# Query/key projection and rotary embedding of the next head group moved into the tail of the current group, with probability transposes alternating between two PSUM tensors

A Trainium2 kernel in raw Bass, reviewed for correctness before it was run.

## The reference

~~~python
import numpy as np
import jax
import jax.numpy as jnp
def _softmax(x, axis=-1):
    return jax.nn.softmax(x, axis=axis)
def _gelu(x):
    return jax.nn.gelu(x, approximate=True)
def _silu(x):
    return jax.nn.silu(x)
def _sigmoid(x):
    return jax.nn.sigmoid(x)
def _layernorm(x, axis=-1, eps=1e-05):
    m = jnp.mean(x, axis=axis, keepdims=True)
    v = jnp.var(x, axis=axis, keepdims=True)
    return (x - m) / jnp.sqrt(v + eps)
def _scatter_add(tgt, idx, src, axis=0):
    return tgt.at[idx].add(src)
def _segment_sum(src, seg, n):
    return jax.ops.segment_sum(src, seg, n)
kernel_name = 'mk_sandwich_d2_jaxref_r8_7dfe58'
def setup_inputs(seed: int=0):
    np.random.seed(seed)
    _w = jnp.asarray
    def _L0_attn_setup():
        import jax, jax.numpy as jnp
        import numpy as np
        H = 32
        HKV = 8
        D = 512
        HD = D // H
        S = 128
        MASK_OUT = 0.9
        MIN_REMAIN = 128
        THETA = 10000.0
        def rope_tables(seq_len, hd):
            inv_freq = 1.0 / THETA ** (jnp.arange(0, hd, 2, dtype=jnp.float32) / hd)
            t = jnp.arange(seq_len, dtype=jnp.float32)
            freqs = jnp.outer(t, inv_freq)
            emb = jnp.concatenate([freqs, freqs], axis=-1)
            return (jnp.cos(emb), jnp.sin(emb))
        def rotate_half(x):
            x1, x2 = jnp.split(x, 2, axis=-1)
            return jnp.concatenate([-x2, x1], axis=-1)
        def apply_rope(x, cos, sin):
            return x * cos + rotate_half(x) * sin
        key = jax.random.key(seed)
        k0, k1, k2, k3, k4 = jax.random.split(key, 5)
        hidden_states = jax.random.normal(k0, (1, S, D), jnp.float32)
        Wq = jax.random.normal(k1, (D, D), jnp.float32) * 0.02
        Wk = jax.random.normal(k2, (HKV * HD, D), jnp.float32) * 0.02
        Wv = jax.random.normal(k3, (HKV * HD, D), jnp.float32) * 0.02
        Wo = jax.random.normal(k4, (D, D), jnp.float32) * 0.02
        return {'hidden_states': hidden_states, 'Wq': Wq, 'Wk': Wk, 'Wv': Wv, 'Wo': Wo}
    _L0_attn_in = _L0_attn_setup()
    def _L0_ffn_setup():
        import jax, jax.numpy as jnp
        import numpy as np
        GROUP_SIZE = 128
        def dequantize(imatrix, scales, zeros, group_size, out_dtype):
            rs = jnp.repeat(scales, group_size, axis=0)
            rz = jnp.repeat(zeros, group_size, axis=0)
            return ((imatrix.astype(rs.dtype) - rz.astype(rs.dtype)) * rs).astype(out_dtype)
        key = jax.random.key(seed)
        ks = jax.random.split(key, 10)
        H, I, G = (512, 1792, GROUP_SIZE)
        B, S = (4, 256)
        x = jax.random.normal(ks[0], (B, S, H), dtype=jnp.float32)
        gate_w = jax.random.randint(ks[1], (H, I), 0, 16, dtype=jnp.int32)
        gate_z = jax.random.randint(ks[2], (H // G, I), 0, 16, dtype=jnp.int32)
        gate_s = jax.random.uniform(ks[3], (H // G, I), dtype=jnp.float32) * 0.01
        up_w = jax.random.randint(ks[4], (H, I), 0, 16, dtype=jnp.int32)
        up_z = jax.random.randint(ks[5], (H // G, I), 0, 16, dtype=jnp.int32)
        up_s = jax.random.uniform(ks[6], (H // G, I), dtype=jnp.float32) * 0.01
        down_w = jax.random.randint(ks[7], (I, H), 0, 16, dtype=jnp.int32)
        down_z = jax.random.randint(ks[8], (I // G, H), 0, 16, dtype=jnp.int32)
        down_s = jax.random.uniform(ks[9], (I // G, H), dtype=jnp.float32) * 0.01
        return {'x': x, 'gate_w': gate_w, 'gate_z': gate_z, 'gate_s': gate_s, 'up_w': up_w, 'up_z': up_z, 'up_s': up_s, 'down_w': down_w, 'down_z': down_z, 'down_s': down_s}
    _L0_ffn_in = _L0_ffn_setup()
    def _L1_attn_setup():
        import jax, jax.numpy as jnp
        import numpy as np
        B, S, HID = (2, 256, 512)
        H, P, N, G, K = (128, 64, 128, 8, 4)
        INTER = H * P
        CONV_DIM = INTER + 2 * G * N
        CHUNK = 128
        EPS = 1e-05
        DT_MIN, DT_MAX = (0.0, 100.0)
        def _segsum(a):
            c = a.shape[-1]
            s = jnp.cumsum(a, axis=-1)
            diff = s[..., :, None] - s[..., None, :]
            mask = jnp.tril(jnp.ones((c, c), dtype=bool))
            return jnp.where(mask, diff, -jnp.inf)
        key = jax.random.key(seed)
        ks = jax.random.split(key, 4)
        proj = INTER + CONV_DIM + H
        return {'x': jax.random.normal(ks[0], (B, S, HID), jnp.float32), 'in_proj_w': jax.random.normal(ks[1], (proj, HID), jnp.float32) * 0.02, 'conv_w': jax.random.normal(ks[2], (CONV_DIM, 1, K), jnp.float32) * 0.2, 'conv_b': jnp.zeros((CONV_DIM,), jnp.float32), 'dt_bias': jnp.ones((H,), jnp.float32), 'A_log': jnp.log(jnp.arange(1, H + 1, dtype=jnp.float32)), 'D': jnp.ones((H,), jnp.float32), 'norm_w': jnp.ones((INTER,), jnp.float32), 'out_proj_w': jax.random.normal(ks[3], (HID, INTER), jnp.float32) * 0.02}
    _L1_attn_in = _L1_attn_setup()
    def _L1_ffn_setup():
        import jax, jax.numpy as jnp
        import numpy as np
        D_MODEL = 512
        D_FF = 1376
        key = jax.random.key(seed)
        k1, k2, k3, k4 = jax.random.split(key, 4)
        x = jax.random.normal(k1, (2, 256, D_MODEL), dtype=jnp.float32)
        W_gate = jax.random.normal(k2, (D_FF, D_MODEL), dtype=jnp.float32) * D_MODEL ** (-0.5)
        W_up = jax.random.normal(k3, (D_FF, D_MODEL), dtype=jnp.float32) * D_MODEL ** (-0.5)
        W_down = jax.random.normal(k4, (D_MODEL, D_FF), dtype=jnp.float32) * D_FF ** (-0.5)
        return {'x': x, 'W_gate': W_gate, 'W_up': W_up, 'W_down': W_down}
    _L1_ffn_in = _L1_ffn_setup()
    _d = {'L0_attn_hidden_states': _L0_attn_in['hidden_states'], 'L0_attn_Wq': _L0_attn_in['Wq'], 'L0_attn_Wk': _L0_attn_in['Wk'], 'L0_attn_Wv': _L0_attn_in['Wv'], 'L0_attn_Wo': _L0_attn_in['Wo'], 'L0_ffn_gate_w': _L0_ffn_in['gate_w'], 'L0_ffn_gate_z': _L0_ffn_in['gate_z'], 'L0_ffn_gate_s': _L0_ffn_in['gate_s'], 'L0_ffn_up_w': _L0_ffn_in['up_w'], 'L0_ffn_up_z': _L0_ffn_in['up_z'], 'L0_ffn_up_s': _L0_ffn_in['up_s'], 'L0_ffn_down_w': _L0_ffn_in['down_w'], 'L0_ffn_down_z': _L0_ffn_in['down_z'], 'L0_ffn_down_s': _L0_ffn_in['down_s'], 'L1_attn_in_proj_w': _L1_attn_in['in_proj_w'], 'L1_attn_conv_w': _L1_attn_in['conv_w'], 'L1_attn_conv_b': _L1_attn_in['conv_b'], 'L1_attn_dt_bias': _L1_attn_in['dt_bias'], 'L1_attn_A_log': _L1_attn_in['A_log'], 'L1_attn_D': _L1_attn_in['D'], 'L1_attn_norm_w': _L1_attn_in['norm_w'], 'L1_attn_out_proj_w': _L1_attn_in['out_proj_w'], 'L1_ffn_W_gate': _L1_ffn_in['W_gate'], 'L1_ffn_W_up': _L1_ffn_in['W_up'], 'L1_ffn_W_down': _L1_ffn_in['W_down']}
    _x0 = _d['L0_attn_hidden_states']
    _d['L0_attn_hidden_states'] = jax.random.normal(jax.random.fold_in(jax.random.key(seed), 1), (1, 1024, 512), dtype=_x0.dtype)
    del _x0
    return _d
def reference(L0_attn_hidden_states, L0_attn_Wq, L0_attn_Wk, L0_attn_Wv, L0_attn_Wo, L0_ffn_gate_w, L0_ffn_gate_z, L0_ffn_gate_s, L0_ffn_up_w, L0_ffn_up_z, L0_ffn_up_s, L0_ffn_down_w, L0_ffn_down_z, L0_ffn_down_s, L1_attn_in_proj_w, L1_attn_conv_w, L1_attn_conv_b, L1_attn_dt_bias, L1_attn_A_log, L1_attn_D, L1_attn_norm_w, L1_attn_out_proj_w, L1_ffn_W_gate, L1_ffn_W_up, L1_ffn_W_down):
    def _L0_attn_ref(hidden_states, Wq, Wk, Wv, Wo):
        import jax, jax.numpy as jnp
        import numpy as np
        H = 32
        HKV = 8
        D = 512
        HD = D // H
        S = 128
        MASK_OUT = 0.9
        MIN_REMAIN = 128
        THETA = 10000.0
        def rope_tables(seq_len, hd):
            inv_freq = 1.0 / THETA ** (jnp.arange(0, hd, 2, dtype=jnp.float32) / hd)
            t = jnp.arange(seq_len, dtype=jnp.float32)
            freqs = jnp.outer(t, inv_freq)
            emb = jnp.concatenate([freqs, freqs], axis=-1)
            return (jnp.cos(emb), jnp.sin(emb))
        def rotate_half(x):
            x1, x2 = jnp.split(x, 2, axis=-1)
            return jnp.concatenate([-x2, x1], axis=-1)
        def apply_rope(x, cos, sin):
            return x * cos + rotate_half(x) * sin
        B, Sq, Dm = hidden_states.shape
        dtype = hidden_states.dtype
        neg = jnp.finfo(dtype).min
        q = (hidden_states @ Wq.T).reshape(B, Sq, H, HD).transpose(0, 2, 1, 3)
        k = (hidden_states @ Wk.T).reshape(B, Sq, HKV, HD).transpose(0, 2, 1, 3)
        v = (hidden_states @ Wv.T).reshape(B, Sq, HKV, HD).transpose(0, 2, 1, 3)
        rep = H // HKV
        k = jnp.repeat(k, rep, axis=1)
        v = jnp.repeat(v, rep, axis=1)
        cos, sin = rope_tables(Sq, HD)
        qr = apply_rope(q, cos, sin)
        kr = apply_rope(k, cos, sin)
        draft = jnp.einsum('bhqd,bhkd->bhqk', qr, kr)
        qi = jnp.arange(Sq)
        ki = jnp.arange(Sq)
        causal_future = qi[:, None] < ki[None, :]
        draft = draft + jnp.where(causal_future, neg, jnp.asarray(0.0, dtype))
        num_remain = max(min(Sq, MIN_REMAIN), Sq - int(Sq * MASK_OUT))
        _, draft_indices = jax.lax.top_k(draft, num_remain)
        mask = jnp.full((B, H, Sq, Sq), neg, dtype)
        b_idx = jnp.arange(B)[:, None, None, None]
        h_idx = jnp.arange(H)[None, :, None, None]
        s_idx = jnp.arange(Sq)[None, None, :, None]
        mask = mask.at[b_idx, h_idx, s_idx, draft_indices].set(0.0)
        mask = jnp.where(causal_future[None, None, :, :], neg, mask)
        scores = jnp.einsum('bhqd,bhkd->bhqk', qr, kr) / np.sqrt(HD).astype(np.float32) + mask
        attn = jax.nn.softmax(scores, axis=-1)
        out = jnp.einsum('bhqk,bhkd->bhqd', attn, v)
        out = out.transpose(0, 2, 1, 3).reshape(B, Sq, Dm)
        return out @ Wo.T
    def _L0_ffn_ref(x, gate_w, gate_z, gate_s, up_w, up_z, up_s, down_w, down_z, down_s):
        import jax, jax.numpy as jnp
        import numpy as np
        GROUP_SIZE = 128
        def dequantize(imatrix, scales, zeros, group_size, out_dtype):
            rs = jnp.repeat(scales, group_size, axis=0)
            rz = jnp.repeat(zeros, group_size, axis=0)
            return ((imatrix.astype(rs.dtype) - rz.astype(rs.dtype)) * rs).astype(out_dtype)
        dt = x.dtype
        gate_proj = dequantize(gate_w, gate_s, gate_z, GROUP_SIZE, dt)
        up_proj = dequantize(up_w, up_s, up_z, GROUP_SIZE, dt)
        down_proj = dequantize(down_w, down_s, down_z, GROUP_SIZE, dt)
        gate = jax.nn.silu(jnp.dot(x, gate_proj))
        up = jnp.dot(x, up_proj)
        return jnp.dot(gate * up, down_proj)
    def _L1_attn_ref(x, in_proj_w, conv_w, conv_b, dt_bias, A_log, D, norm_w, out_proj_w):
        import jax, jax.numpy as jnp
        import numpy as np
        B, S, HID = (2, 256, 512)
        H, P, N, G, K = (128, 64, 128, 8, 4)
        INTER = H * P
        CONV_DIM = INTER + 2 * G * N
        CHUNK = 128
        EPS = 1e-05
        DT_MIN, DT_MAX = (0.0, 100.0)
        def _segsum(a):
            c = a.shape[-1]
            s = jnp.cumsum(a, axis=-1)
            diff = s[..., :, None] - s[..., None, :]
            mask = jnp.tril(jnp.ones((c, c), dtype=bool))
            return jnp.where(mask, diff, -jnp.inf)
        b, s, _ = x.shape
        proj = jnp.einsum('bsd,ed->bse', x, in_proj_w)
        gate = proj[..., :INTER]
        hBC = proj[..., INTER:INTER + CONV_DIM]
        dt = proj[..., INTER + CONV_DIM:]
        xc = jnp.transpose(hBC, (0, 2, 1))
        xc = jax.lax.conv_general_dilated(xc, conv_w, (1,), [(K - 1, 0)], dimension_numbers=('NCH', 'OIH', 'NCH'), feature_group_count=CONV_DIM)
        xc = xc + conv_b[None, :, None]
        hBC = jax.nn.silu(jnp.transpose(xc, (0, 2, 1)))
        hs = hBC[..., :INTER].reshape(b, s, H, P)
        Bm = hBC[..., INTER:INTER + G * N].reshape(b, s, G, N)
        Cm = hBC[..., INTER + G * N:].reshape(b, s, G, N)
        A = -jnp.exp(A_log)
        dt = jnp.clip(jax.nn.softplus(dt + dt_bias), DT_MIN, DT_MAX)
        rep = H // G
        Bh = jnp.repeat(Bm, rep, axis=2)
        Ch = jnp.repeat(Cm, rep, axis=2)
        nc = s // CHUNK
        xch = (hs * dt[..., None]).reshape(b, nc, CHUNK, H, P)
        Bc = Bh.reshape(b, nc, CHUNK, H, N)
        Cc = Ch.reshape(b, nc, CHUNK, H, N)
        A_dt = (dt * A).reshape(b, nc, CHUNK, H).transpose(0, 3, 1, 2)
        A_cum = jnp.cumsum(A_dt, axis=-1)
        L = jnp.exp(_segsum(A_dt))
        Y_diag = jnp.einsum('bzlhn,bzshn,bhzls,bzshp->bzlhp', Cc, Bc, L, xch)
        decay_states = jnp.exp(A_cum[..., -1:] - A_cum)
        states = jnp.einsum('bzlhn,bhzl,bzlhp->bzhpn', Bc, decay_states, xch)
        states_p = jnp.concatenate([jnp.zeros_like(states[:, :1]), states], axis=1)
        A_last = jnp.pad(A_cum[..., -1], ((0, 0), (0, 0), (1, 0)))
        decay_chunk = jnp.exp(_segsum(A_last))
        new_states = jnp.einsum('bhzc,bchpn->bzhpn', decay_chunk, states_p)
        prev = new_states[:, :-1]
        Y_off = jnp.einsum('bzlhn,bzhpn,bhzl->bzlhp', Cc, prev, jnp.exp(A_cum))
        Y = (Y_diag + Y_off).reshape(b, s, H, P) + hs * D[None, None, :, None]
        y = Y.reshape(b, s, INTER)
        g = y * jax.nn.silu(gate)
        gg = g.reshape(b, s, G, INTER // G)
        var = jnp.mean(gg * gg, axis=-1, keepdims=True)
        gg = gg * jax.lax.rsqrt(var + EPS)
        out = gg.reshape(b, s, INTER) * norm_w
        return jnp.einsum('bsi,oi->bso', out, out_proj_w)
    def _L1_ffn_ref(x, W_gate, W_up, W_down):
        import jax, jax.numpy as jnp
        import numpy as np
        D_MODEL = 512
        D_FF = 1376
        out_shape = x.shape[:-1] + (W_down.shape[0],)
        xf = x.reshape(-1, x.shape[-1])
        up = jnp.einsum('td,fd->tf', xf, W_up)
        gate = jax.nn.silu(jnp.einsum('td,fd->tf', xf, W_gate))
        h = gate * up
        y = jnp.einsum('tf,df->td', h, W_down)
        return y.reshape(out_shape)
    x = L0_attn_hidden_states
    x = x + _layernorm(_L0_attn_ref(_layernorm(x, axis=-1), L0_attn_Wq, L0_attn_Wk, L0_attn_Wv, L0_attn_Wo), axis=-1)
    x = x + _layernorm(_L0_ffn_ref(_layernorm(x, axis=-1), L0_ffn_gate_w, L0_ffn_gate_z, L0_ffn_gate_s, L0_ffn_up_w, L0_ffn_up_z, L0_ffn_up_s, L0_ffn_down_w, L0_ffn_down_z, L0_ffn_down_s), axis=-1)
    x = x + _layernorm(_L1_attn_ref(_layernorm(x, axis=-1), L1_attn_in_proj_w, L1_attn_conv_w, L1_attn_conv_b, L1_attn_dt_bias, L1_attn_A_log, L1_attn_D, L1_attn_norm_w, L1_attn_out_proj_w), axis=-1)
    x = x + _layernorm(_L1_ffn_ref(_layernorm(x, axis=-1), L1_ffn_W_gate, L1_ffn_W_up, L1_ffn_W_down), axis=-1)
    return x
_drawn_inputs = setup_inputs
def setup_inputs(seed=0):
    import zlib
    import numpy as np
    out = dict(_drawn_inputs(seed))
    spreads = {'L1_attn_conv_b': (0.0, 0.1),
     'L1_attn_dt_bias': (1.0, 0.6),
     'L1_attn_D': (1.0, 0.2),
     'L1_attn_norm_w': (1.0, 0.2)}
    factors = {'L1_attn_A_log': 8.0}
    for name, (base, spread) in spreads.items():
        noise = np.random.default_rng([zlib.crc32(name.encode()), seed]).standard_normal(out[name].shape)
        drawn = base * np.exp(spread * noise) if base else spread * noise
        out[name] = jnp.asarray(drawn.astype(out[name].dtype))
    for name, factor in factors.items():
        out[name] = (out[name] * factor).astype(out[name].dtype)
    return out
~~~

## The kernel before

This version passed the check below.

Parts that the change does not touch are left out, as marked.

~~~python
from contextlib import ExitStack
import numpy as np
import concourse.bass as bass
from concourse import mybir
F32 = mybir.dt.float32
I32 = mybir.dt.int32
ALU = mybir.AluOpType
ACT = mybir.ActivationFunctionType
AX = mybir.AxisListType
BF16 = mybir.dt.bfloat16
P = 128
S = 1024
D = 512
NT = S // P
KD = D // P
HALF = 512
NH, NKV, HD = 32, 8, 16
REP = NH // NKV
TOPK = 128
ROUNDS = TOPK // 8
UNITS = NT * REP
SELECTING = UNITS - REP
TILE_ORDER = [0, 7, 5, 2, 1, 6, 4, 3]
BATCHES = ((4, 20, 12), (20, 32, 27))
FLAG_B_AT = 17
SEARCH = 5
EARLY = 3
PER_ROUND = 4
COUNT_ORDER = [(0, i) for i in range(EARLY)] + [(b, i + (EARLY if b == 0 else 0)) for i in range(SEARCH)
                                                for b in (1, 0) if b or i + EARLY < SEARCH]
LATE_EVERY = 5
EXPS = 3
AIM = 124.5
SAMPLE = 256
PICK_STEPS = 90
FORCE = 0
KEYS = [(TILE_ORDER[u // REP] + 1) * P for u in range(UNITS)]
SC_AT = [sum(KEYS[:u]) for u in range(UNITS)]
EPS = 1e-5
LOW = -1.0e30
MH, MP, MN, MG = 128, 64, 128, 8
INTER = MH * MP
GC = INTER // MG
GH = MH // MG
CT = GC // P
TAPS = 4
NORMS = 4
def build_program(nc, a, out):
    ctx = ExitStack()
    def sem(name):
        return ctx.enter_context(nc.semaphore(name))
    def psum(name, shape):
        return ctx.enter_context(nc.psum_tensor(name, shape, F32))
    def allocator(stack):
        def sb(name, shape, dt=F32):
            return stack.enter_context(nc.sbuf_tensor(name, shape, dt))
        return sb
    sb = allocator(ctx)
    pA, pB, pC, pD = (psum(n, [P, 2 * HALF]) for n in ("pA", "pB", "pC", "pD"))
    x_res = sb("x_res", [P, NT, D])
    xT = sb("xT", [P, KD, S])
    y_acc = sb("y_acc", [P, NT, D])
    ident = sb("ident", [P, P])
    tri_le = sb("tri_le", [P, P])
    tri_gt = sb("tri_gt", [P, P])
# ... lines 66 to 188 left out
    def dve_stats(dve, link, src, n):
# ... lines 190 to 194 left out
        link(last)
        nc.vector.tensor_scalar(var_eps[:, :], mean_var[:, :, 1], EPS, None, ALU.add).then_inc(var_ready, 1)
        dve.wait_ge(std_ready, n + 1)
        link(nc.vector.reciprocal(rstd[:, :], std[:, :]))
# ... lines 199 to 224 left out
    def act_copy_xT(act, n):
        for t in range(NT):
            act.wait_ge(xn_turned, n * NT + t + 1)
            src = pA[:, (t % 2) * HALF:(t % 2 + 1) * HALF].rearrange("p (k c) -> p k c", k=KD)
            nc.scalar.activation(xT[:, :, t * P:(t + 1) * P], src, ACT.Copy).then_inc(xT_ready, 1)
    x_final = sem("x_final")
    x_stored = sem("x_stored")
    def credit(eng, s, n):
        eng.sem_inc(s, n)
    CONSTS = 9 * 16
    wait_carried = [sem("wait_carried_dve"), sem("wait_carried_pool")]
    def apart(eng):
        eng.sem_inc(wait_carried[eng is nc.gpsimd], 1)
    scores_used = sem("scores_used")
    neg_max_ready = sem("neg_max_ready")
    var_ln = [sem("var_known_a"), sem("var_known_b")]
# ... lines 241 to 250 left out
    good_total = sem("good_total")
    good_read = sem("good_read")
    strike_step = sem("strike_step")
    chosen = sem("chosen")
# ... lines 255 to 257 left out
    def keys(u):
        return (unit(u)[0] + 1) * P
    def scores_of(u):
        return sc[:, SC_AT[u]:SC_AT[u] + keys(u)]
    N_ACT = [mid - lo for lo, _, mid in BATCHES]
    N_DVE = [hi - mid for _, hi, mid in BATCHES]
    def counts_before(n, b, i):
        return sum(n[b_] for b_, _ in COUNT_ORDER[:COUNT_ORDER.index((b, i))])
    def batch_of(u):
        return 0 if u < BATCHES[1][0] else 1
    def attn_loads(sp):
        sp.dma_start(x_res[:, :, :], a["x"]).then_inc(x_loaded, 16)
        for dst, src in ((ident, "ident"), (tri_le, "tri_le"), (tri_gt, "tri_gt"), (ones, "ones"),
                         (cosT, "cosT"), (sinT, "sinT")):
            sp.dma_start(dst[:, :], a[src]).then_inc(const_loaded, 16)
        sp.dma_start(tabs[:, :, :], a["tabs"]).then_inc(const_loaded, 16)
        sp.dma_start(w_v[:, :, :], a["w_v"]).then_inc(const_loaded, 16)
        sp.dma_start(w_o[:, :, :], a["w_o"]).then_inc(const_loaded, 16)
        with sp.Fori(0, NKV) as g:
            sp.wait_ge(qk_used, g + 1)
            sp.dma_start(w_qk[:, :], a["w_qk"][bass.ds(g, 1)].rearrange("a p m k c -> (a p) m k c"))\
                .then_inc(wqk_loaded, 16)
    def attn_pe(pe):
        pe.wait_ge(const_loaded, CONSTS)
        pe_turn_x(pe, 0)
        pe.wait_ge(xT_ready, NT)
        for t in range(NT):
            if t >= 2:
                pe.wait_ge(v_copied, t - 1)
            dst = pB[:, (t % 2) * HALF:(t % 2) * HALF + P]
            for k in range(KD):
                last = nc.tensor.matmul(dst, xT[:, k, t * P:(t + 1) * P], w_v[:, k, :],
                                        start=(k == 0), stop=(k == KD - 1))
            last.then_inc(v_ready, 1)
        pe.wait_ge(v_copied, NT)
        with pe.Fori(0, NKV) as g:
            pe.wait_ge(wqk_loaded, 16 * (g + 1))
            pe.wait_ge(good_read, 2 * g + 1)
            for m in range(4):
                ps = (pA, pB)[m % 2]
                if m < 2:
                    pe.wait_ge(scores_used, g * UNITS + 2)
                else:
                    pe.wait_ge(rope_used, 4 * g + m - 1)
                for half in range(2):
                    for k in range(KD):
                        last = nc.tensor.matmul(ps[:, half * HALF:(half + 1) * HALF], w_qk[:, m, k, :],
                                                xT[:, k, half * HALF:(half + 1) * HALF],
                                                start=(k == 0), stop=(k == KD - 1))
                last.then_inc(rope_q, 1)
            pe.wait_ge(qkT_ready, 2 * g + 2)
            pe.wait_ge(masks_ready, 2)
            for u in range(UNITS):
                t, h = unit(u)
                if u < 2:
                    pe.wait_ge(rope_used, 4 * g + 3 + u)
                else:
                    pe.wait_ge(scores_used, g * UNITS + u + 1)
                ps = (pA, pB)[u % 2]
                n = keys(u)
                for c in range(0, n, HALF):
                    e = min(n, c + HALF)
                    nc.tensor.matmul(ps[:, c:e], qT[HD * 2 * h:HD * 2 * (h + 1), t * P:(t + 1) * P],
                                     kT[HD * 2 * h:HD * 2 * (h + 1), c:e], start=True, stop=(e < n))
                nc.tensor.matmul(ps[:, n - P:n], ident_h[:, :], future_h[:, :], start=False, stop=True)\
                    .then_inc(scores_ready, 1)
            def flag(b):
                pe.wait_ge(good_summed, 2 * g + b + 1)
                pe.wait_ge(good_read, 2 * g + b + 1)
                lo_, hi_, _ = BATCHES[b]
                nc.tensor.matmul(pA[0:1, 0:hi_ - lo_], ones[:, 0:1], tmp[:, lo_ - REP:hi_ - REP],
                                 start=True, stop=True).then_inc(good_total, 1)
            def turn(u):
                if u < REP:
                    pe.wait_ge(exp_ready, g * UNITS + UNITS + u + 1)
                else:
                    pe.wait_ge(probs_ready, g * SELECTING + u - REP + 1)
                pe.wait_ge(probsT_ready, g * UNITS + u + 1)
                for k in range(keys(u) // P):
                    last = nc.tensor.transpose(pC[:, k * P:(k + 1) * P], ex[:, u % EXPS, k * P:(k + 1) * P], ident[:, :])
                last.then_inc(probs_turned, 1)
            def weigh(u):
                j, h = divmod(u, REP)
                nk = keys(u) // P
                pe.wait_ge(probsT_ready, g * UNITS + u + 2)
                if h == 0:
                    pe.wait_ge(heads_used, g * NT + j + 1)
                at = (j % 2) * HALF + h * (HD + 1)
                for k in range(nk):
                    last = nc.tensor.matmul(pD[:, at:at + HD + 1], pT[:, u % 2, k, :],
                                            v_grp[:, k, :], start=(k == 0), stop=(k == nk - 1))
                last.then_inc(heads_ready, 1)
            for u in range(UNITS):
                if u == EXPS - 1:
                    flag(0)
                if u == FLAG_B_AT:
                    flag(1)
                turn(u)
                if u >= 1:
                    weigh(u - 1)
            weigh(UNITS - 1)
        pe.wait_ge(heads_used, NKV * NT + 2)
        for t in range(NT):
            if t >= 2:
                pe.wait_ge(ao_ready, t - 1)
            dst = pA[:, (t % 2) * HALF:(t % 2 + 1) * HALF]
            for k in range(KD):
                last = nc.tensor.transpose(dst[:, k * P:(k + 1) * P], y_acc[:, t, k * P:(k + 1) * P], ident[:, :])
            last.then_inc(ao_turned, 1)
        for t in range(NT):
            pe.wait_ge(ao_ready, t + 1)
            if t >= 2:
                pe.wait_ge(wo_copied, t - 1)
            dst = pB[:, (t % 2) * HALF:(t % 2 + 1) * HALF]
            for k in range(KD):
                last = nc.tensor.matmul(dst, xT[:, k, t * P:(t + 1) * P], w_o[:, k, :],
                                        start=(k == 0), stop=(k == KD - 1))
            last.then_inc(wo_done, 1)
    def attn_act(act):
        act_std(act, 0)
        act_copy_xT(act, 0)
        for t in range(NT):
            act.wait_ge(v_ready, t + 1)
            nc.scalar.activation(v_all[:, t, :, 0:HD],
                                 pB[:, (t % 2) * HALF:(t % 2) * HALF + P].rearrange("p (g d) -> p g d", g=NKV),
                                 ACT.Copy).then_inc(v_copied, 1)
        credit(act, exp_ready, UNITS)
        credit(act, act_counted, 2)
        credit(act, probsT_ready, 1)
        with act.Fori(0, NKV) as g:
            def deviation(b):
                lo, hi, _ = BATCHES[b]
                s = slice(lo - REP, hi - REP)
                act.wait_ge(var_ln[b], g + 1)
                nc.scalar.activation(sd[:, s], sd[:, s], ACT.Ln).then_inc(sd_step, 1)
# ... lines 393 to 399 left out
                    act.wait_ge(act_counted, done + u - lo + 1)
                    nc.scalar.activation(junk[:, (u - lo + counts_before(N_ACT, b, i)) % 2, 0:keys(u)], scores_of(u),
                                         ACT.Sign, bias=neg_thr[:, u - REP:u - REP + 1],
                                         accum_out=cur[:, u - REP, 1:2]).then_inc(act_counted, 1)
            def exponentials(u):
                if u < REP:
                    act.wait_ge(neg_max_ready, g + 1)
                elif u == BATCHES[0][0] or u == BATCHES[1][0]:
                    act.wait_ge(chosen, 2 * g + batch_of(u) + 1)
                if u >= EXPS:
                    act.wait_ge(probs_turned, g * UNITS + u - EXPS + 1)
                nc.scalar.activation(ex[:, u % EXPS, 0:keys(u)], scores_of(u), ACT.Exp, bias=neg_max[:, u:u + 1],
                                     scale=1.0 / float(np.sqrt(HD))).then_inc(exp_ready, 1)
            def copy_probs(u):
                act.wait_ge(probs_turned, g * UNITS + u + 1)
                if u >= 2:
                    act.wait_ge(heads_ready, g * UNITS + u - 1)
                n = keys(u)
                nc.scalar.activation(pT[:, u % 2, 0:n // P, :], pC[:, 0:n].rearrange("p (n c) -> p n c", c=P),
                                     ACT.Copy).then_inc(probsT_ready, 1)
            deviation(0)
            for b, i in COUNT_ORDER:
                if (b, i) == (1, 0):
                    deviation(1)
                count(b, i)
            for u in range(EXPS - 1):
                exponentials(u)
            for u in range(UNITS):
                if u + EXPS - 1 < UNITS:
                    exponentials(u + EXPS - 1)
                copy_probs(u)
        for t in range(NT):
            act.wait_ge(ao_turned, t + 1)
            src = pA[:, (t % 2) * HALF:(t % 2 + 1) * HALF].rearrange("p (k c) -> p k c", k=KD)
            nc.scalar.activation(xT[:, :, t * P:(t + 1) * P], src, ACT.Copy).then_inc(ao_ready, 1)
        for t in range(NT):
            act.wait_ge(wo_done, t + 1)
            nc.scalar.activation(y_acc[:, t, :], pB[:, (t % 2) * HALF:(t % 2 + 1) * HALF], ACT.Copy).then_inc(wo_copied, 1)
        act_std(act, 1)
        act_std(act, 2)
    def attn_pool(pool):
        with pool.Fori(0, NKV) as g:
            def lower(u):
                z = zb[:, (u - REP) % 3, 0:keys(u)]
                pool.wait_ge(below_masked, g * SELECTING + u - REP + 1)
                nc.gpsimd.tensor_tensor(z, scores_of(u), z, ALU.add).then_inc(below_ready, 1)
            for u in range(REP, UNITS):
                lower(u)
    def attn_dve(dve, link):
        link(nc.vector.memset(v_all[:, :, :, HD:HD + 1], 1.0))
        dve.wait_ge(x_loaded, 16)
        dve_norm_into(dve, link, 0, 0)
        dve.wait_ge(v_copied, NT)
        dve.wait_ge(const_loaded, CONSTS)
        nc.vector.tensor_copy(ident_h[:, :], ident[:, :]).then_inc(masks_ready, 1)
        link(nc.vector.tensor_tensor(zb[:, 0, 0:P], tri_le[:, :], ident[:, :], ALU.subtract))
        nc.vector.tensor_scalar(future_h[:, :], zb[:, 0, 0:P], LOW, None, ALU.mult).then_inc(masks_ready, 1)
        for k in range(8):
            link(nc.vector.memset(iota8[:, k:k + 1], float(k)))
        credit(dve, heads_used, 2)
        credit(dve, best_taken, 3)
        credit(dve, dve_counted, 2)
        credit(dve, qk_used, 1)
        credit(dve, scores_used, 2)
        credit(dve, good_read, 1)
        zt, it, inv_n, half_n, n_seen = (tabs[:, i, :] for i in range(5))
        with dve.Fori(0, NKV) as g:
            steps = [0]
            def step(ins):
                steps[0] += 1
                ins.then_inc(pick_step, 1)
                dve.wait_ge(pick_step, g * PICK_STEPS + steps[0])
            nc.vector.tensor_copy(v_grp[:, :, :], v_all[:, :, bass.ds(g, 1), :].rearrange("p t a d -> p (t a) d"))
            for m, dst in ((0, qT), (1, kT)):
                dve.wait_ge(rope_q, 4 * g + 2 * m + 1)
                nc.vector.tensor_tensor(zb[:, 0, :], pA[:, :], cosT[:, :], ALU.mult).then_inc(rope_used, 1)
                dve.wait_ge(rope_q, 4 * g + 2 * m + 2)
                nc.vector.tensor_tensor(zb[:, 1, :], pB[:, :], sinT[:, :], ALU.mult).then_inc(rope_used, 1)
                dve.wait_ge(rope_used, 4 * g + 2 * m + 2)
                nc.vector.tensor_tensor(dst[:, :], zb[:, 0, :], zb[:, 1, :], ALU.add).then_inc(qkT_ready, 1)
                dve.wait_ge(qkT_ready, 2 * g + m + 1)
            dve.sem_inc(qk_used, 1)
            def take(u):
                dve.wait_ge(scores_ready, g * UNITS + u + 1)
                dve.wait_ge(exp_ready, g * UNITS + u + 1)
                nc.vector.tensor_scalar(scores_of(u), (pA, pB)[u % 2][:, 0:keys(u)], 1.0, None, ALU.mult, ALU.max,
                                        accum_out=row_max[:, u:u + 1]).then_inc(scores_used, 1)
            def sample(u):
                dve.wait_ge(scores_used, g * UNITS + u + 3)
                return nc.vector.bn_stats(st6[:, u - REP, :], scores_of(u)[:, 0:min(SAMPLE, keys(u) - P)])
            def variance(b):
                lo, hi, _ = BATCHES[b]
                s = slice(lo - REP, hi - REP)
                nc.vector.tensor_tensor(mean[:, s], st6[:, s, 1], st6[:, s, 4], ALU.add)
                step(nc.vector.tensor_tensor(sd[:, s], st6[:, s, 2], st6[:, s, 5], ALU.add))
                nc.vector.tensor_scalar(mean[:, s], mean[:, s], 0.5, None, ALU.mult)
                nc.vector.scalar_tensor_tensor(out=sd[:, s], in0=sd[:, s], scalar=1e-20, in1=inv_n[:, s],
                                               op0=ALU.max, op1=ALU.mult).then_inc(var_ln[b], 1)
            def first_thresholds(b):
                lo_, hi_, _ = BATCHES[b]
                s = slice(lo_ - REP, hi_ - REP)
                dve.wait_ge(sd_ready[b], g + 1)
                nc.vector.tensor_tensor(slope[:, s], it[:, s], sd[:, s], ALU.mult)
                step(nc.vector.tensor_tensor(tmp[:, s], zt[:, s], sd[:, s], ALU.mult))
                step(nc.vector.tensor_tensor(cur[:, s, 0], tmp[:, s], mean[:, s], ALU.add))
                nc.vector.tensor_scalar(neg_thr[:, s], cur[:, s, 0], -1.0, None, ALU.mult).then_inc(thr_ready[b], 1)
                nc.vector.scalar_tensor_tensor(out=lo[:, s, 0], in0=sd[:, s], scalar=-6.0, in1=mean[:, s],
                                               op0=ALU.mult, op1=ALU.add)
                nc.vector.scalar_tensor_tensor(out=hi[:, s, 0], in0=sd[:, s], scalar=6.0, in1=mean[:, s],
                                               op0=ALU.mult, op1=ALU.add)
                nc.vector.tensor_copy(lo[:, s, 1], n_seen[:, s])
                step(nc.vector.memset(hi[:, s, 1], 0.0))
            def count(b, i):
# ... lines 513 to 515 left out
                for u in range(mid, hi_):
                    dve.wait_ge(dve_counted, done + u - mid + 1)
                    nc.vector.tensor_scalar(dve_junk[:, (before + u - mid) % 2, 0:keys(u)], scores_of(u),
                                            cur[:, u - REP, 0:1], None, ALU.is_ge, ALU.add,
                                            accum_out=cur[:, u - REP, 1:2]).then_inc(dve_counted, 1)
            def narrow(b, i):
# ... lines 522 to 558 left out
            def best_below(u):
                dve.wait_ge(below_ready, g * SELECTING + u - REP + 1)
                apart(dve)
                nc.vector.max(cand[:, u - REP, 1:9], zb[:, (u - REP) % 3, 0:keys(u)]).then_inc(best_taken, 1)
            def strike_out(u):
                s_u, w_u, m_u = scores_of(u), zb[:, 0, 0:keys(u)], zb[:, 1, 0:keys(u)]
# ... lines 565 to 582 left out
            def choose(b):
# ... lines 584 to 596 left out
                dve.wait_ge(good_total, 2 * g + b + 1)
                nc.vector.tensor_copy(good_n[0:1, 0:n], pA[0:1, 0:n]).then_inc(good_read, 1)
                dve.wait_ge(good_read, 2 * g + b + 2)
                step(nc.vector.tensor_reduce(good_min[0:1, 0:1], good_n[0:1, 0:n], AX.X, ALU.min))
                apart(dve)
# ... lines 602 to 610 left out
            def drop(u):
                e = ex[:, u % EXPS, 0:keys(u)]
                dve.wait_ge(exp_ready, g * UNITS + UNITS + u + 1)
                nc.vector.scalar_tensor_tensor(out=e, in0=scores_of(u), scalar=thr[:, u - REP:u - REP + 1], in1=e,
                                               op0=ALU.is_ge, op1=ALU.mult).then_inc(probs_ready, 1)
            def finish_tile(j):
                t = TILE_ORDER[j]
                dve.wait_ge(heads_ready, g * UNITS + j * REP + REP)
                at = (j % 2) * HALF
                o = pD[:, at:at + REP * (HD + 1)].rearrange("p (h d) -> p h d", h=REP)
# ... lines 621 to 649 left out
            nc.vector.tensor_scalar(neg_max[:, :], row_max[:, :], -1.0 / float(np.sqrt(HD)), None, ALU.mult)\
                .then_inc(neg_max_ready, 1)
            late = COUNT_ORDER[COUNT_ORDER.index((0, SEARCH - 1)) + 2:]
            for b, i in COUNT_ORDER[EARLY:-len(late)]:
                search(b, i)
# ... lines 655 to 662 left out
                    search(*late[(u - a0 + 1) // LATE_EVERY - 1])
            narrow(1, SEARCH - 1)
            choose(0)
            mask_below(b0)
            mask_below(b0 + 1)
            for i in range(a1 - a0):
                u = b0 + i
                if u < b1:
                    if u + 2 < b1:
                        mask_below(u + 2)
                    best_below(u)
                drop(a0 + i)
                if i >= 2 and (i - 2) % REP == 0:
                    finish_tile((a0 + i) // REP - 1)
                if i == FLAG_B_AT - a0 - 1:
                    choose(1)
            for u in range(b0, b1):
                drop(u)
                if (u - 2) % REP == 0:
                    finish_tile(u // REP - 1)
            finish_tile(NT - 1)
            assert steps[0] == PICK_STEPS, steps[0]
        dve.wait_ge(wo_copied, NT)
        dve_residual(dve, link, 1)
    def ffn_plan(name, nf, quant, w_gu_src, w_d_src, norm):
        names = ("gu_raw_used", "d_raw_used", "gu_ready", "d_ready", "gu_used",
                 "d_used", "gate_ready", "silu_ready", "up_ready", "h_ready", "down_ready", "added", "dq_step")
        sems = {s: sem(f"{name}_{s}") for s in names}
        for s in ("gu_loaded", "d_loaded"):
            sems[s] = [sem(f"{name}_{s}_{p}") for p in ("even", "odd")]
        return dict(sems, nf=nf, quant=quant, gu=w_gu_src, d=w_d_src, norm=norm, pairs=(nf - 1) // 2)
    def ffn_steps(eng, f, step, first, tail):
        first()
        with eng.Fori(0, f["pairs"]) as j:
            for p in range(2):
                step(2 * j + 1 + p, (1 + p) % 2, j + p)
        for it in range(2 * f["pairs"] + 1, f["nf"]):
            tail(it, it % 2, it // 2)
    def ffn_loads(sp, f):
        gu_free = f["gu_raw_used"] if f["quant"] else f["gu_used"]
        d_free = f["d_raw_used"] if f["quant"] else f["d_used"]
        def load(it, par, nth):
            sp.wait_ge(gu_free, it + 1)
            if f["quant"]:
# ... lines 707 to 710 left out
                sp.dma_start(q_gu_s[:, par], a["gu_s"][bass.ds(it, 1)].to_broadcast([P, 2, KD, P]))\
                    .then_inc(f["gu_loaded"][par], 16)
            else:
                sp.dma_start(w_gu[:, par], f["gu"][bass.ds(it, 1)].rearrange("a p m k c -> p (a m) k c"))\
                    .then_inc(f["gu_loaded"][par], 16)
# ... lines 716 to 757 left out
    def ffn_act(act, f):
        act_copy_xT(act, f["norm"])
        credit(act, f["silu_ready"], 1)
        def silu(it, par, nth):
            act.wait_ge(f["gate_ready"], it + 1)
            act.wait_ge(f["h_ready"], it + 1)
            nc.scalar.activation(ff_gate[:, :], pA[:, :], ACT.Silu).then_inc(f["silu_ready"], 1)
        ffn_steps(act, f, silu, lambda: silu(0, 0, 0), silu)
    def ffn_dve(dve, f, link):
# ... lines 767 to 797 left out
        def hidden(it, par):
            dve.wait_ge(f["silu_ready"], it + 2)
            dve.wait_ge(f["up_ready"], it + 1)
            dve.sem_inc(f["gu_used"], 1)
            nc.vector.tensor_tensor(ff_h[:, par, :], pB[:, :], ff_gate[:, :], ALU.mult).then_inc(f["h_ready"], 1)
        def add_down(it, par):
            for t in range(NT):
                dve.wait_ge(f["down_ready"], it * NT + t + 1)
                ps = (pC, pD)[t // 2 % 2][:, (t % 2) * HALF:(t % 2 + 1) * HALF]
                nc.vector.tensor_tensor(y_acc[:, t, :], y_acc[:, t, :], ps, ALU.add).then_inc(f["added"], 1)
            dve.sem_inc(f["d_used"], 1)
        def first():
# ... lines 810 to 828 left out
    NC = CT + 2
    QH = 4
    NQ = GH // QH
# ... lines 832 to 845 left out
    def mamba_loads(sp):
        sp.wait_ge(xn_turned, 2 * NT + 1)
        for dst, src in ((w_dt[:, :, :], "w_dt"), (dt_bias[:, :], "dt_bias"), (a_neg[:, :], "a_log"),
                         (d_skip[:, :], "d_skip")):
            sp.dma_start(dst, a[src]).then_inc(m["const_loaded"], 16)
        with sp.Fori(0, MG) as g:
            sp.wait_ge(m["conv_w_used"], g + 1)
# ... lines 853 to 866 left out
    def mamba_pe(pe):
# ... lines 868 to 884 left out
        with pe.Fori(0, MG) as g:
            def project(c):
                pe.wait_ge(hbc_loaded[c % 2], 16 * (g * (NC // 2) + c // 2 + 1))
                for half in range(2):
                    pe.wait_ge(m["proj_copied"], g * 2 * NC + 2 * c + half + 1)
                    for k in range(KD):
                        last = nc.tensor.matmul(pA[:, half * HALF:(half + 1) * HALF], w_hbc[:, c % 2, k, :],
# ... lines 892 to 933 left out
            for z in range(NT):
# ... lines 935 to 945 left out
                nc.tensor.matmul(pD[:, 0:P], bT[:, tok], cT[:, tok], start=True, stop=True)
                nc.tensor.transpose(pD[:, P:2 * P], bT[:, tok], ident[:, :]).then_inc(m["cb_raw"], 1)
                def sum_quad(j):
                    n = (g * NT + z) * NQ + j + 1
# ... lines 950 to 989 left out
    def mamba_act(act):
# ... lines 991 to 1011 left out
        with act.Fori(0, MG) as g:
            def copy_proj(c):
                act.wait_ge(m["conv_ready"], g * NC + c + 1)
                for half in range(2):
                    act.wait_ge(m["proj_ready"], g * 2 * NC + 2 * c + half + 1)
                    nc.scalar.activation(conv_in[:, c % 2, TAPS - 1 + half * HALF:TAPS - 1 + (half + 1) * HALF],
                                         pA[:, half * HALF:(half + 1) * HALF], ACT.Copy).then_inc(m["proj_copied"], 1)
                act.sem_inc(m["hbc_used"], 1)
            def copy_hs(c):
# ... lines 1021 to 1026 left out
            for c in range(NC):
# ... lines 1028 to 1032 left out
                dst = conv_out[:, c % 2, :] if c < CT else (bT, cT)[c - CT][:, :]
                nc.scalar.activation(dst, conv_out[:, c % 2, :], ACT.Silu).then_inc(m["silu_ready"], 1)
                if 1 <= c <= CT:
                    copy_hs(c - 1)
# ... lines 1037 to 1051 left out
            for z in range(NT):
# ... lines 1053 to 1055 left out
                act.wait_ge(m["g_ready"], g * NT + z + 1)
                nc.scalar.activation(gate_s[:, :], pA[:, :], ACT.Silu).then_inc(m["gate_silu"], 1)
                act.wait_ge(m["cb_raw"], g * NT + z + 1)
                if z:
# ... lines 1060 to 1075 left out
    def mamba_pool(pool):
# ... lines 1077 to 1079 left out
        with pool.Fori(0, MG) as g:
            for z in range(NT):
                def tri_quad(j):
# ... lines 1083 to 1087 left out
                    nc.gpsimd.tensor_tensor(dA_tri[:, j % 2], tri, col, ALU.mult).then_inc(m["dA_ready"], 1)
                def scaled(dst, col, ready):
                    apart(pool)
                    nc.gpsimd.tensor_tensor(dst[:, :].rearrange("p (h d) -> p h d", h=GH),
# ... lines 1092 to 1110 left out
    def mamba_dve(dve, link):
# ... lines 1112 to 1118 left out
        nc.vector.tensor_tensor(dt_all[:, :, :], pA[:, :].rearrange("p (t h) -> p t h", h=MH), rows(dt_bias),
                                ALU.add).then_inc(m["dt_step"], 1)
        dve.wait_ge(m["dt_act"], 3)
        nc.vector.tensor_scalar(x_dt[:, :], x_dt[:, :], 1.0, None, ALU.add).then_inc(m["dt_step"], 1)
        dve.wait_ge(m["dt_act"], 4)
        flat = dt_all[:, :, :].rearrange("p t h -> p (t h)")
# ... lines 1125 to 1140 left out
        with dve.Fori(0, MG) as g:
            dve.wait_ge(m["conv_w_loaded"], 16 * (g + 1))
            for c in range(NC):
# ... lines 1144 to 1150 left out
                nc.vector.tensor_scalar(o, conv_in[:, c % 2, TAPS - 1:TAPS - 1 + S], w_conv[:, c, TAPS - 1:TAPS],
                                        w_conv[:, c, TAPS:TAPS + 1], ALU.mult, ALU.add).then_inc(m["conv_step"], 1)
                for k in range(TAPS - 2, -1, -1):
                    dve.wait_ge(m["conv_step"], own + TAPS - 1 - k)
                    ins = nc.vector.scalar_tensor_tensor(out=o, in0=conv_in[:, c % 2, k:k + S],
                                                         scalar=w_conv[:, c, k:k + 1], in1=o,
                                                         op0=ALU.mult, op1=ALU.add)
                    ins.then_inc(m["conv_step"] if k else m["conv_ready"], 1)
            dve.wait_ge(m["conv_ready"], g * NC + NC + 2)
            dve.sem_inc(m["conv_w_used"], 1)
# ... lines 1161 to 1164 left out
            def variance(z):
                dve.wait_ge(m["sq_ready"], g * NT + z + 1)
                nc.vector.tensor_scalar(ssq[:, :], ssq[:, :], 1.0 / GC, EPS, ALU.mult, ALU.add).then_inc(m["v_ready"], 1)
            def add_out(z):
                dve.wait_ge(m["rstd_ready"], g * NT + z + 1)
# ... lines 1170 to 1175 left out
            for z in range(NT):
# ... lines 1177 to 1196 left out
                dve.wait_ge(m["skip_ready"], g * NT + z + 2)
                nc.vector.tensor_tensor(y_tok[:, :], pB[:, :], y_tok[:, :], ALU.add).then_inc(m["y_read"], 1)
                dve.wait_ge(m["y_read"], g * NT + z + 2)
                if z:
                    nc.vector.tensor_tensor(y_tok[:, :], y_tok[:, :], y_off[:, :], ALU.add).then_inc(m["y_step"], 1)
                    dve.wait_ge(m["y_step"], g * (NT - 1) * 2 + 2 * z - 1)
                dve.wait_ge(m["gate_silu"], g * NT + z + 2)
# ... lines 1204 to 1206 left out
                if z < NT - 1:
                    if z:
# ... lines 1209 to 1211 left out
                        dve.wait_ge(m["state_raw"], g * (NT - 1) + z + 1)
                        nc.vector.tensor_tensor(state[:, :], pC[:, :], state[:, :], ALU.add).then_inc(m["state_ready"], 1)
                    else:
                        dve.wait_ge(m["state_raw"], g * (NT - 1) + z + 1)
                        nc.vector.tensor_copy(state[:, :], pC[:, :]).then_inc(m["state_ready"], 1)
                else:
                    dve.sem_inc(m["y_step"], 1)
# ... lines 1219 to 1255 left out
    def _(dve):
# ... lines 1257 to 1266 left out
        dve_residual(dve, link, 7)
        dve.sem_inc(x_final, 1)
    ctx.close()
def rope_constants():
    inv = (1.0 / np.float32(10000.0) ** (np.arange(0, HD, 2, dtype=np.float32) / HD)).astype(np.float32)
    freqs = np.outer(np.arange(S, dtype=np.float32), inv).astype(np.float32)
    emb = np.concatenate([freqs, freqs], axis=-1)
    sign = np.where(np.arange(HD) < HD // 2, -1.0, 1.0).astype(np.float32)
    cos, sin = np.zeros((2, P, S), np.float32)
    for h in range(REP):
        cos[2 * HD * h:2 * HD * h + HD] = np.cos(emb).T
        sin[2 * HD * h:2 * HD * h + HD] = (np.sin(emb) * sign).T
    return cos, sin
def search_tables():
    x = np.linspace(-8.0, 8.0, 160001)
    density = np.exp(-x * x / 2) / np.sqrt(2 * np.pi)
    mass = np.cumsum(density) * (x[1] - x[0])
    tabs = np.zeros((P, 5, SELECTING), np.float32)
    for i in range(SELECTING):
        t = TILE_ORDER[i // REP + 1]
        for p in range(P):
            n = t * P + p + 1
            z = np.interp(1.0 - min(AIM, n - 0.5) / n, mass, x)
            tabs[p, :, i] = z, 1.0 / (n * np.exp(-z * z / 2) / np.sqrt(2 * np.pi)), 1.0 / min(SAMPLE, t * P), (t + 1) * P / 2, n
    return tabs
def lay_out(x, wq, wk, wv, wo, gate_w, gate_z, gate_s, up_w, up_z, up_s, down_w, down_z, down_s,
            in_w, conv_w, conv_b, dt_bias, a_log, d_skip, norm_w, out_w, f_gate, f_up, f_down):
    k_tiles = lambda w: w.reshape(KD, P, -1).transpose(1, 0, 2)
    cos, sin = rope_constants()
    r = np.arange(P)
    arrays = {
        "x": x.reshape(NT, P, D).transpose(1, 0, 2),
        "ident": np.eye(P, dtype=np.float32), "ones": np.ones((P, P), np.float32),
        "tri_le": (r[:, None] <= r[None, :]).astype(np.float32),
        "tri_gt": (r[:, None] > r[None, :]).astype(np.float32),
        "cosT": cos, "sinT": sin, "tabs": search_tables(),
        "w_v": k_tiles(wv.T), "w_o": k_tiles(wo.T),
    }
    half = (np.arange(HD) + HD // 2) % HD
    w_qk = np.zeros((NKV, P, 4, KD, P), np.float32)
    q = wq.T.reshape(D, NKV, REP, HD)
    k = wk.T.reshape(D, NKV, HD)
    for g in range(NKV):
        for h in range(REP):
            c = slice(2 * HD * h, 2 * HD * h + HD)
            for m, w in enumerate((q[:, g, h], q[:, g, h][:, half], k[:, g], k[:, g][:, half])):
                w_qk[g, :, m, :, c] = w.reshape(KD, P, HD).transpose(1, 0, 2)
    arrays["w_qk"] = w_qk
    def ff_tiles(gate, up, nf):
        both = np.zeros((nf, P, 2, KD, P), gate.dtype)
        for m, w in enumerate((gate, up)):
            full = np.zeros((D, nf * P), w.dtype)
            full[:, :w.shape[1]] = w
            both[:, :, m] = full.reshape(KD, P, nf, P).transpose(2, 1, 0, 3)
        return both
    nq = gate_w.shape[1] // P
    arrays["gu_i"] = ff_tiles(gate_w, up_w, nq)
    for name, g_, u_ in (("gu_z", gate_z, up_z), ("gu_s", gate_s, up_s)):
# ... lines 1325 to 1328 left out
    arrays["w_gu"] = ff_tiles(f_gate.T, f_up.T, nf)
    w_d = np.zeros((nf * P, D), np.float32)
    w_d[:f_down.shape[1]] = f_down.T
    arrays["w_d"] = w_d.reshape(nf, P, D)
# ... lines 1333 to 1347 left out
_NAMES = ["L0_attn_hidden_states", "L0_attn_Wq", "L0_attn_Wk", "L0_attn_Wv", "L0_attn_Wo", "L0_ffn_gate_w",
# ... lines 1349 to 1352 left out
def kernel(**inputs):
# ... lines 1354 to 1357 left out
    aps = {n: nc.dram_tensor(n + "_dram", w.shape, mybir.dt.from_np(w.dtype), kind="ExternalInput").ap()
           for n, w in arrays.items()}
    out = nc.dram_tensor("out_dram", (S, D), F32, kind="ExternalOutput").ap()
# ... lines 1361 to 1364 left out
~~~

## The change

The attention loop ran each key/value group's query/key projection and rotary embedding at the head of its trip, when the other engines had little to do. This version cuts that work into eight matmul pieces and four rotary steps of 512 columns. Group 0 runs before the loop, and group g+1 is threaded between the last softmax units of group g; a ninth, all-zero weight block keeps the last trip uniform. To loosen the transpose chain, the probability transposes alternate between `pC` and `pB`.

~~~diff
--- before.py
+++ after.py
@@ -29,8 +29,11 @@
 COUNT_ORDER = [(0, i) for i in range(EARLY)] + [(b, i + (EARLY if b == 0 else 0)) for i in range(SEARCH)
                                                 for b in (1, 0) if b or i + EARLY < SEARCH]
 LATE_EVERY = 5
 EXPS = 3
+PIECES = 8
+PROJECT_AT = (18, 19, 22, 23, 25, 26, 28, 29)
+ROPE_AT = (20, 24, 27, 30)
 AIM = 124.5
 SAMPLE = 256
 PICK_STEPS = 90
 FORCE = 0
@@ -272,9 +275,9 @@
             sp.dma_start(dst[:, :], a[src]).then_inc(const_loaded, 16)
         sp.dma_start(tabs[:, :, :], a["tabs"]).then_inc(const_loaded, 16)
         sp.dma_start(w_v[:, :, :], a["w_v"]).then_inc(const_loaded, 16)
         sp.dma_start(w_o[:, :, :], a["w_o"]).then_inc(const_loaded, 16)
-        with sp.Fori(0, NKV) as g:
+        with sp.Fori(0, NKV + 1) as g:
             sp.wait_ge(qk_used, g + 1)
             sp.dma_start(w_qk[:, :], a["w_qk"][bass.ds(g, 1)].rearrange("a p m k c -> (a p) m k c"))\
                 .then_inc(wqk_loaded, 16)
     def attn_pe(pe):
@@ -289,29 +292,28 @@
                 last = nc.tensor.matmul(dst, xT[:, k, t * P:(t + 1) * P], w_v[:, k, :],
                                         start=(k == 0), stop=(k == KD - 1))
             last.then_inc(v_ready, 1)
         pe.wait_ge(v_copied, NT)
+        def project(g, r):
+            if r == 0:
+                pe.wait_ge(wqk_loaded, 16 * (g + 1))
+            if r >= 2:
+                pe.wait_ge(rope_used, PIECES * g + r - 1)
+            half, m = r // 2 % 2, r // 4 * 2 + r % 2
+            for k in range(KD):
+                last = nc.tensor.matmul(pA[:, (r % 2) * HALF:(r % 2 + 1) * HALF], w_qk[:, m, k, :],
+                                        xT[:, k, half * HALF:(half + 1) * HALF],
+                                        start=(k == 0), stop=(k == KD - 1))
+            last.then_inc(rope_q, 1)
+        for r in range(PIECES):
+            project(0, r)
         with pe.Fori(0, NKV) as g:
-            pe.wait_ge(wqk_loaded, 16 * (g + 1))
-            pe.wait_ge(good_read, 2 * g + 1)
-            for m in range(4):
-                ps = (pA, pB)[m % 2]
-                if m < 2:
-                    pe.wait_ge(scores_used, g * UNITS + 2)
-                else:
-                    pe.wait_ge(rope_used, 4 * g + m - 1)
-                for half in range(2):
-                    for k in range(KD):
-                        last = nc.tensor.matmul(ps[:, half * HALF:(half + 1) * HALF], w_qk[:, m, k, :],
-                                                xT[:, k, half * HALF:(half + 1) * HALF],
-                                                start=(k == 0), stop=(k == KD - 1))
-                last.then_inc(rope_q, 1)
-            pe.wait_ge(qkT_ready, 2 * g + 2)
+            pe.wait_ge(qkT_ready, PIECES // 2 * (g + 1))
             pe.wait_ge(masks_ready, 2)
             for u in range(UNITS):
                 t, h = unit(u)
                 if u < 2:
-                    pe.wait_ge(rope_used, 4 * g + 3 + u)
+                    pe.wait_ge(rope_used, PIECES * (g + 1))
                 else:
                     pe.wait_ge(scores_used, g * UNITS + u + 1)
                 ps = (pA, pB)[u % 2]
                 n = keys(u)
@@ -331,11 +333,12 @@
                 if u < REP:
                     pe.wait_ge(exp_ready, g * UNITS + UNITS + u + 1)
                 else:
                     pe.wait_ge(probs_ready, g * SELECTING + u - REP + 1)
-                pe.wait_ge(probsT_ready, g * UNITS + u + 1)
+                if u >= 2:
+                    pe.wait_ge(probsT_ready, g * UNITS + u)
                 for k in range(keys(u) // P):
-                    last = nc.tensor.transpose(pC[:, k * P:(k + 1) * P], ex[:, u % EXPS, k * P:(k + 1) * P], ident[:, :])
+                    last = nc.tensor.transpose((pC, pB)[u % 2][:, k * P:(k + 1) * P], ex[:, u % EXPS, k * P:(k + 1) * P], ident[:, :])
                 last.then_inc(probs_turned, 1)
             def weigh(u):
                 j, h = divmod(u, REP)
                 nk = keys(u) // P
@@ -352,8 +355,12 @@
                     flag(0)
                 if u == FLAG_B_AT:
                     flag(1)
                 turn(u)
+                if u in PROJECT_AT:
+                    if u == PROJECT_AT[0]:
+                        pe.wait_ge(good_read, 2 * g + 3)
+                    project(g + 1, PROJECT_AT.index(u))
                 if u >= 1:
                     weigh(u - 1)
             weigh(UNITS - 1)
         pe.wait_ge(heads_used, NKV * NT + 2)
@@ -414,9 +421,9 @@
                 act.wait_ge(probs_turned, g * UNITS + u + 1)
                 if u >= 2:
                     act.wait_ge(heads_ready, g * UNITS + u - 1)
                 n = keys(u)
-                nc.scalar.activation(pT[:, u % 2, 0:n // P, :], pC[:, 0:n].rearrange("p (n c) -> p n c", c=P),
+                nc.scalar.activation(pT[:, u % 2, 0:n // P, :], (pC, pB)[u % 2][:, 0:n].rearrange("p (n c) -> p n c", c=P),
                                      ACT.Copy).then_inc(probsT_ready, 1)
             deviation(0)
             for b, i in COUNT_ORDER:
                 if (b, i) == (1, 0):
@@ -462,24 +469,29 @@
         credit(dve, qk_used, 1)
         credit(dve, scores_used, 2)
         credit(dve, good_read, 1)
         zt, it, inv_n, half_n, n_seen = (tabs[:, i, :] for i in range(5))
+        def rope(g, i):
+            dst, half = (qT, kT)[i // 2], slice(i % 2 * HALF, (i % 2 + 1) * HALF)
+            if i >= 2:
+                dve.wait_ge(qkT_ready, PIECES // 2 * g + i - 1)
+            dve.wait_ge(rope_q, PIECES * g + 2 * i + 1)
+            nc.vector.tensor_tensor(zb[:, 0, half], pA[:, 0:HALF], cosT[:, half], ALU.mult).then_inc(rope_used, 1)
+            dve.wait_ge(rope_q, PIECES * g + 2 * i + 2)
+            nc.vector.tensor_tensor(zb[:, 1, half], pA[:, HALF:2 * HALF], sinT[:, half], ALU.mult).then_inc(rope_used, 1)
+            dve.wait_ge(rope_used, PIECES * g + 2 * i + 2)
+            nc.vector.tensor_tensor(dst[:, half], zb[:, 0, half], zb[:, 1, half], ALU.add).then_inc(qkT_ready, 1)
+        for i in range(PIECES // 2):
+            rope(0, i)
+        dve.wait_ge(qkT_ready, PIECES // 2)
+        dve.sem_inc(qk_used, 1)
         with dve.Fori(0, NKV) as g:
             steps = [0]
             def step(ins):
                 steps[0] += 1
                 ins.then_inc(pick_step, 1)
                 dve.wait_ge(pick_step, g * PICK_STEPS + steps[0])
             nc.vector.tensor_copy(v_grp[:, :, :], v_all[:, :, bass.ds(g, 1), :].rearrange("p t a d -> p (t a) d"))
-            for m, dst in ((0, qT), (1, kT)):
-                dve.wait_ge(rope_q, 4 * g + 2 * m + 1)
-                nc.vector.tensor_tensor(zb[:, 0, :], pA[:, :], cosT[:, :], ALU.mult).then_inc(rope_used, 1)
-                dve.wait_ge(rope_q, 4 * g + 2 * m + 2)
-                nc.vector.tensor_tensor(zb[:, 1, :], pB[:, :], sinT[:, :], ALU.mult).then_inc(rope_used, 1)
-                dve.wait_ge(rope_used, 4 * g + 2 * m + 2)
-                nc.vector.tensor_tensor(dst[:, :], zb[:, 0, :], zb[:, 1, :], ALU.add).then_inc(qkT_ready, 1)
-                dve.wait_ge(qkT_ready, 2 * g + m + 1)
-            dve.sem_inc(qk_used, 1)
             def take(u):
                 dve.wait_ge(scores_ready, g * UNITS + u + 1)
                 dve.wait_ge(exp_ready, g * UNITS + u + 1)
                 nc.vector.tensor_scalar(scores_of(u), (pA, pB)[u % 2][:, 0:keys(u)], 1.0, None, ALU.mult, ALU.max,
@@ -677,10 +689,14 @@
                 if i == FLAG_B_AT - a0 - 1:
                     choose(1)
             for u in range(b0, b1):
                 drop(u)
+                if u in ROPE_AT:
+                    rope(g + 1, ROPE_AT.index(u))
                 if (u - 2) % REP == 0:
                     finish_tile(u // REP - 1)
+            dve.wait_ge(qkT_ready, PIECES // 2 * (g + 2))
+            dve.sem_inc(qk_used, 1)
             finish_tile(NT - 1)
             assert steps[0] == PICK_STEPS, steps[0]
         dve.wait_ge(wo_copied, NT)
         dve_residual(dve, link, 1)
@@ -1302,9 +1318,9 @@
         "cosT": cos, "sinT": sin, "tabs": search_tables(),
         "w_v": k_tiles(wv.T), "w_o": k_tiles(wo.T),
     }
     half = (np.arange(HD) + HD // 2) % HD
-    w_qk = np.zeros((NKV, P, 4, KD, P), np.float32)
+    w_qk = np.zeros((NKV + 1, P, 4, KD, P), np.float32)
     q = wq.T.reshape(D, NKV, REP, HD)
     k = wk.T.reshape(D, NKV, HD)
     for g in range(NKV):
         for h in range(REP):
~~~

## The check

The check is the build for the chip, then a run in the instruction-level simulator with its race detector on. The run must end, and the outputs must be finite and agree with the reference within bounds. The ways it can end:

A. it passes
B. a data race: two accesses to the same memory (SBUF, PSUM or DRAM) that nothing orders, a PSUM bank conflict among them
C. a semaphore race: a wait that different increments can meet, or an increment or clear that is not ordered with a wait and can change what the wait sees
D. deadlock or hang: instructions wait on each other for ever, whether the build finds the cycle, the simulator stops, or the run times out
E. NaN or inf turns up in an output or on the way
F. wrong values: finite, but they differ from the reference by more than the check allows
G. a read of memory that was never written or still holds another tile's data, or an access out of bounds
H. the build refuses the kernel: no space, an operand or instruction that the hardware rules do not allow, or a check of the builder such as low-precision accumulation
I. the chip stops the program with an error

## The review, before the run

**Piece and step mapping.** In `project`, `half, m = r // 2 % 2, r // 4 * 2 + r % 2` gives (half, m) = (0,0), (0,1), (1,0), (1,1), (0,2), (0,3), (1,2), (1,3). `rope` step i reads pieces 2i and 2i+1 and writes `qT` halves 0 and 1, then `kT` halves 0 and 1. The two agree.

**`pA`, PE against DVE.** Piece r overwrites the bank read for piece r-2. That read brings `rope_used` to 8g+r-1, exactly the wait in `project`. Each 512-column fp32 half is one bank, so PE and DVE work in different banks.
- Pieces 0 and 1 follow flag(1). `pe.wait_ge(good_read, 2 * g + 3)` equals credit 1 plus two per group, so DVE has read the flag row.
- The next scores wait for `PIECES * (g + 1)`.
- The `ao` transposes after the loop wait on the last `heads_used`, which follows every rotary read on DVE.

**`pB` and `pC`.** `probsT_ready` has credit 1, so copy_probs(u-2) brings it to 32g+u, the new wait in `turn`.
- For u = 0 and 1, weigh(31) of the previous group already waited for 32g+1, which is copy_probs(31).
- turn(1) overwrites a bank that `take` read. It waits for `exp_ready`, which follows `neg_max_ready`, which follows every take. Safe.

**`w_qk` loads.** `qk_used` starts at 1, reaches 2 after the prologue and 3+g after trip g. SP trip k needs k+1, and trip 8 needs 9, reached at the end of g=6. Piece 0 of the dummy group needs `wqk_loaded` 144, which is nine loads. The DRAM array has `NKV + 1` blocks, so the slice stays in bounds. Only one load is in flight at a time.

**`qT` and `kT`.** DVE overwrites them at u≥20, after it waited for all 32 `scores_ready` of the group. PE reads them after `qkT_ready` 4(g+1), which the four steps supply.

**`zb`.** This is the most shared buffer.
- The last `best_below` is at i=11 and choose(1) at i=12, so Pool is finished with it.
- rope(g+1, 0) follows drop(20). That waits for exp(20), which waits for `chosen` 2g+2, so the strike-out work is complete.
- Steps 2 and 3 wait for the step two earlier, which used the same half.
- `dve.wait_ge(qkT_ready, PIECES // 2 * (g + 2))` closes it before the next group's masks.

**`v_grp`.** The copy now follows the group's rotary steps, so `qkT_ready` no longer covers it. PE still waits for `scores_used` from takes that come later on DVE before any `weigh`. This relies on in-order DVE completion, as the old wait did. The overwrite is guarded by finish_tile(7).

**Deadlock.** PE emits pieces after turns 18, 19, 22, 23, 25, 26, 28, 29; DVE runs steps after drops 20, 24, 27, 30.
- Step 0 needs turn(19), so drop(19). Step 1 needs turn(23), so drop(23). Step 2 needs turn(26), and step 3 needs turn(29). Each drop is earlier on DVE.
- Piece 2 (u=22) needs step 0 after drop(20), piece 4 (u=25) step 1, piece 6 (u=28) step 2. None needs a later drop.
- finish_tile 4, 5, 6 at u=22, 26, 30 need weigh 19, 23, 27, issued at PE u=20, 24, 28. weigh(24) needs finish_tile(4) and weigh(28) needs finish_tile(5); both come earlier.
- The prologue interleaves the same way.

**Numerics and start flags.** Each piece accumulates four matmuls contiguously with start on the first. The arithmetic is unchanged, and the zero group's result is never used.

**Least trust.** The `zb` reuse in the tail deserves the least trust, along with the left-out allocation: `w_qk`, `qT`, `kT` and `zb` now live to the end of group 7. If a feed-forward load shares their bytes and is credited early, it would race. The visible code, where DVE waits for `wo_copied` before its residual, suggests otherwise.

Chances: A 87, B 5, C 1, D 2, E 0.5, F 2, G 1, H 1, I 0.5.

Forecast: A

## The result

The version passed the check.

## Which parts matter

Each of these was run through the same check:

- the change without its part at lines 313 to 337 (from `pe.wait_ge(rope_used, 4 * g + 3 + u)`) of the kernel before: gave wrong values ("output 0 (1, 1024, 512): relative error 9.676e-01 (under 2e-2 is asked for); farthest at (0, 214, 398): -9.324113845825195 for 3.8442459106445312")

## Why

The change moves work without changing the arithmetic, so it needs every shared place to have an order, every producer and consumer to name the same address, and no two engines to wait on each other.

**Probability transposes.** PE writes `(pC, pB)[u % 2]` in `turn`, and ScalarE reads `(pC, pB)[u % 2]` in `copy_probs`. The one run with a part left out bears on this pair. Its lines, 313 to 337, cover the `rope_used` wait before the scores, the wait in `turn` and the transpose's destination.

With those lines back in their old form, every transpose goes to `pC` while odd units are still copied from `pB`. There the copy finds scores left by odd units, and the run gave finite wrong values, relative error 9.676e-01. The two other reverted lines do not explain that. The old wait `g * UNITS + u + 1` is stricter than the new one, and the old `rope_used` target is lower but sits behind the `qkT_ready` wait, which already implies all eight reads. Neither was run alone.

The looser wait `pe.wait_ge(probsT_ready, g * UNITS + u)` is exact. With credit 1, that count means copies 0 to u-2 are done, and copy u-2 was the last reader of the same tensor. Units 0 and 1 have no `probsT_ready` wait of their own, but `weigh(31)` of the previous trip waited for that trip's last copy, and unit 1's `exp_ready` wait follows the takes that read `pB`. `weigh(u - 2)`, earlier on PE, already waits for the same count, `g * UNITS + u`, so the wait in `turn` repeats it, and one less in its target would by itself change nothing (not run).

**`pA`.** Each piece fills one 512-column fp32 half, which is one bank, and `pe.wait_ge(rope_used, PIECES * g + r - 1)` is the count after the read of piece r-2. In the loop the first two pieces of a group follow the flag row, and `pe.wait_ge(good_read, 2 * g + 3)` is the credit of 1 plus two reads in each of g+1 groups. The next trip's scores wait for `PIECES // 2 * (g + 1)` adds.

**Order between PE and DVE in the tail.** PE issues pieces after turns 18, 19, 22, 23, 25, 26, 28 and 29. DVE issues steps after drops 20, 24, 27 and 30. Step i waits for piece 2i+1, whose turn needs no drop later than one that DVE has already issued: 19, 23, 26, 29. Pieces 2, 4 and 6 wait for a read of steps 0, 1 and 2, which follow drops 20, 24 and 27, while PE stands at 22, 25 and 28. Putting a step before the drop that its piece's turn needs would make PE and DVE wait on each other (not run).

**The ninth group.** The last trip projects group 8. Nine loads run because of `sp.Fori(0, NKV + 1)`, and `w_qk` has `NKV + 1` blocks. `qk_used` is 1 by credit, 2 after the prologue and 9 after seven trips, which is what the ninth load asks. With the old loop bound, piece 0 of group 8 would wait for 144 and see 128 (not run).

**`zb`, `qT`, `kT`.** Step 0 follows `drop(20)`, behind `chosen` for the second batch, and the last `best_below` is earlier still. `qT` and `kT` are overwritten after DVE has waited for all the trip's `scores_ready`. The trip ends with `dve.wait_ge(qkT_ready, PIECES // 2 * (g + 2))` before `zb` is used again.

**Not settled.** Allocation, `mask_below` and parts of `strike_out`, `choose` and `finish_tile` are left out above. For any sharing of bytes there, the passing run is the only evidence. No wait was removed singly, so no run shows which of them are needed; the code shows that the one in `turn` repeats the wait in `weigh(u - 2)`.

## On a chip

The pass says nothing about the gain in time, for which no measurement is shown. The `v_grp` copy carries no increment of its own, so PE relies on later DVE increments to mean that the copy has landed; the Trainium skill's VectorE page says DVE's pipeline flush is not a data-visibility fence, and how far that touches this long chain is not shown.

## The review in hindsight

The forecast was right. What decided it was the counting: "copy_probs(u-2) brings it to 32g+u, the new wait in `turn`" closed the loosened wait, and the list of drops against turns showed that each wait it names in the tail looks back.

There is one real gap. Under "`pB` and `pC`" the review checked only when the tensors are reused. It never said that `copy_probs` selects the same tensor by `u % 2` as the transpose does. The run with a part left out breaks that pairing and nothing else that would give wrong numbers. Setting the two changed lines side by side would have closed it.

The place it trusted least, the shared `zb` and the left-out allocation, showed no fault in the run.

## What to carry to other kernels

When a change makes a buffer alternate by parity, check first that the writer and the reader use the same selector, then that, with two buffers, the wait was loosened by no more than one use. Here the run with the writer's destination and two waits put back was reported as finite wrong values, not as a race, so checking the order alone would not have revealed it. When work for trip g+1 moves into trip g, recount every semaphore with its credits, the prologue and the extra last group.
